# A change to a kernel

A Trainium2 kernel in Tile. Each change is traced through the code before it is run; then its result is given, and at the end why.

## The inputs

The reference program's inputs, by name, type and shape:

~~~text
L0_attn_x: float32 [4, 1024, 256]
L0_attn_wq: float32 [256, 256]
L0_attn_bq: float32 [256]
L0_attn_wk: float32 [256, 256]
L0_attn_bk: float32 [256]
L0_attn_wv: float32 [256, 256]
L0_attn_bv: float32 [256]
L0_attn_wo: float32 [256, 256]
L0_attn_bo: float32 [256]
L0_ffn_wqkv: float32 [2, 256, 1536]
L0_ffn_q_scale: float32 [2, 64]
L0_ffn_k_scale: float32 [2, 64]
L0_ffn_wo: float32 [2, 512, 256]
L0_ffn_ln_g: float32 [2, 256]
L0_ffn_ln_b: float32 [2, 256]
L0_ffn_w1: float32 [2, 256, 1364]
L0_ffn_b1: float32 [2, 1364]
L0_ffn_w2: float32 [2, 682, 256]
L0_ffn_b2: float32 [2, 256]
~~~

## The kernel

This version passes the check below. Parts that the changes do not touch are left out, as marked.

~~~python
from contextlib import ExitStack
import numpy as np
import concourse.bass as bass
import concourse.tile as tile
from concourse import mybir
from concourse._compat import with_exitstack
from concourse.masks import make_identity
F32 = mybir.dt.float32
AF = mybir.ActivationFunctionType
ALU = mybir.AluOpType
AX = mybir.AxisListType
PSUM = bass.MemoryType.PSUM
P = 128
B, T, D = 4, 1024, 256
NW = T // P
NT = B * NW
EPS = 1e-5
NEG = -1.0e30
H, HD, STRIP = 16, 16, 32
NC4 = H // 4
ONE = HD
VW = HD + 1
ASCALE = 0.25
DEPTH, LH, LD = 2, 8, 64
INNER = LH * LD
HID = 682
NF = 6
REST = HID - (NF - 1) * P
N1 = 2 * NF - 1
HALF = D // 2
GRP = 4
SEGQ, SEGK, NSEG = 2 * LH, 2 * LH + 4, 2 * LH + 8
FAST = (4, 2)
NCOL = 4 + DEPTH * (4 + N1)
@with_exitstack
def kernel_body(
# ... lines 37 to 45 left out
    rope: bass.AP,
    scales: bass.AP,
    wqkv: bass.AP,
    wlo: bass.AP,
    w1: bass.AP,
    w2: bass.AP,
    out: bass.AP,
):
    nc = tc.nc
    const = ctx.enter_context(tc.tile_pool(name="const", bufs=1))
    y_sb = const.tile([P, NT, D], F32, name="y_sb")
    keep = ctx.enter_context(tc.tile_pool(name="keep", bufs=1, space=bass.MemoryType.DRAM))
    x_keep = keep.tile([B, P, NW, D], F32, name="x_keep")
    la = ctx.enter_context(tc.tile_pool(name="la", bufs=1))
    actx = ExitStack()
    xpool = actx.enter_context(tc.tile_pool(name="xpool", bufs=2))
    xs = {}
    def load_x(b, t0, t1):
        if t0 == 0:
            xs[b] = xpool.tile([P, NW, D], F32, tag="x", name=f"x_{b}")
        nc.sync.dma_start(
            xs[b][:, t0:t1, :], x[b, t0 * P : t1 * P, :].rearrange("(t p) d -> p t d", p=P),
        )
    load_x(0, 0, NW // 2)
    load_x(0, NW // 2, NW)
    layer = {}
    def load_attn(l):
        wqkv_sb = la.tile([P, 2, 3 * INNER], F32, tag="wqkv", name=f"wqkv_{l}")
        nc.sync.dma_start(wqkv_sb, wqkv[l].rearrange("(c p) n -> p c n", p=P))
        layer.setdefault(l, {}).update(wqkv=wqkv_sb)
    def load_tab(l, i):
        if i == 0:
            sc_sb = la.tile([P, 1, 4 * LD], F32, tag="sc", name=f"sc_{l}")
            nc.sync.dma_start(sc_sb, scales[l : l + 1].partition_broadcast(P))
            layer.setdefault(l, {}).update(sc=sc_sb)
        tab = la.tile([P, GRP, 4 * LD], F32, tag=f"tab{i}", name=f"tab{i}_{l}")
        rows = rope[i * GRP * P : (i + 1) * GRP * P, :]
        nc.sync.dma_start(tab, rows.rearrange("(w p) n -> p w n", p=P))
        layer[l]["flat", i] = tab
        layer[l]["tab", i] = tab.rearrange("p w (a s d) -> p w a s d", a=2, s=2)
    def scale_tab(l, i):
        tab = layer[l]["flat", i]
        nc.gpsimd.tensor_tensor(
            tab, tab, layer[l]["sc"].to_broadcast([P, GRP, 4 * LD]), ALU.mult
        )
    def load_out(l):
        wlo_sb = la.tile([P, NC4, D], F32, tag="wlo", name=f"wlo_{l}")
        nc.sync.dma_start(wlo_sb, wlo[l].rearrange("(c p) n -> p c n", p=P))
        layer[l].update(wlo=wlo_sb)
    cols_sb = const.tile([P, NCOL], F32, name="cols_sb")
    rows_sb = const.tile([P, DEPTH, D], F32, name="rows_sb")
    ident = const.tile([P, P], F32, name="ident")
    make_identity(nc, ident)
    mhalf = const.tile([P, 16], F32, name="mhalf")
    nc.gpsimd.memset(mhalf, -0.5)
    zero = const.tile([P, 1], F32, name="zero")
    nc.gpsimd.memset(zero, 0.0)
    def masked(m, pattern, mult):
        nc.gpsimd.memset(m, 0.0)
        nc.gpsimd.affine_select(
            out=m, in_=m, compare_op=ALU.is_ge, fill=NEG, base=0, pattern=[[pattern, P]],
            channel_multiplier=mult,
        )
    mask_w = const.tile([P, 3 * P], F32, name="mask_w")
# ... lines 110 to 112 left out
    def rstd(pool, var, n, name):
        ve = pool.tile([P, NW], F32, tag="ve", name=f"ve_{name}")
        nc.vector.tensor_scalar_add(ve[:, 0:n], var, EPS)
        rs = pool.tile([P, NW], F32, tag="rs", name=f"rs_{name}")
        nc.gpsimd.tensor_tensor(rs[:, 0:n], ve[:, 0:n], mhalf[:, 0:n], ALU.pow)
        return rs
    with actx:
        aw = actx.enter_context(tc.tile_pool(name="aw", bufs=1))
        a1 = actx.enter_context(tc.tile_pool(name="a1", bufs=1))
        a2 = actx.enter_context(tc.tile_pool(name="a2", bufs=2))
        a3 = actx.enter_context(tc.tile_pool(name="a3", bufs=3))
        a5 = actx.enter_context(tc.tile_pool(name="a5", bufs=5))
        a8 = actx.enter_context(tc.tile_pool(name="a8", bufs=6))
        pat = actx.enter_context(tc.tile_pool(name="pat", bufs=3, space=PSUM))
        pas = actx.enter_context(tc.tile_pool(name="pas", bufs=3, space=PSUM))
        pa1 = actx.enter_context(tc.tile_pool(name="pa1", bufs=2, space=PSUM))
        def one(name):
            return pa1.tile([P, 512], F32, tag="one", name=name)
        mask_c = aw.tile([P, 512], F32, name="mask_c")
        nc.gpsimd.memset(mask_c, 0.0)
        masked(mask_c[:, 384:512], -1, 1)
        wq_sb = aw.tile([P, 2, D], F32, name="wq_sb")
        wk_sb = aw.tile([P, 2, D], F32, name="wk_sb")
        wv_sb = aw.tile([P, 2, D], F32, name="wv_sb")
        wo_sb = aw.tile([P, 2, D], F32, name="wo_sb")
        nc.sync.dma_start(wq_sb, wq.rearrange("(c p) n -> p c n", p=P))
        nc.sync.dma_start(wk_sb, wk.rearrange("(c p) n -> p c n", p=P))
        nc.sync.dma_start(cols_sb, cols)
        nc.sync.dma_start(wv_sb, wv.rearrange("(c p) n -> p c n", p=P))
        rows_c = aw.tile([P, 2, D], F32, name="rows_c")
        nc.sync.dma_start(rows_c, rows[0:2].partition_broadcast(P))
        nc.sync.dma_start(rows_sb, rows[2:].partition_broadcast(P))
        nc.sync.dma_start(wo_sb, wo.rearrange("(c p) n -> p c n", p=P))
        v_sb = []
        for i in range(2):
            v_sb.append(aw.tile([P, NW, H * VW + HD], F32, name=f"v_sb{i}"))
        qbuf = [aw.tile([P, T], F32, name=f"qbuf{i}") for i in range(3)]
        kbuf = [aw.tile([P, T], F32, name=f"kbuf{i}") for i in range(4)]
        nmax = []
        for i in range(NW):
            m = aw.tile([P, 4, STRIP], F32, name=f"nmax{i}")
            nmax.append(m)
        def clear():
            nc.gpsimd.memset(qbuf[1], 0.0)
            nc.gpsimd.memset(kbuf[1], 1.0)
            for v in v_sb:
                nc.gpsimd.memset(v[:, :, H * VW :], 0.0)
                nc.gpsimd.memset(
                    v[:, :, 0 : H * VW].rearrange("p k (h s) -> p k h s", s=VW)[
                        :, :, :, ONE : ONE + 1
                    ],
                    1.0,
                )
            nc.gpsimd.memset(qbuf[2], 0.0)
            for i in (2, 3):
                nc.gpsimd.memset(kbuf[i], 1.0)
        NCH = B * NC4
        UNITS_T = [(0, kt) for kt in range(4)] + [(1, kt) for kt in range(8)]
        UNITS_M = (
# ... lines 172 to 174 left out
        NU = 12
        WARM = 26
        LAG = 2
        stats, xnTs, qTms, dense, avs_, mxs = {}, {}, {}, {}, {}, {}
        qTs, kTs = (lambda n: qbuf[n % 3]), (lambda n: kbuf[n % 4])
        def norm(b, t0=0, t1=NW):
            if t0 == 0:
                xnTs[b] = a1.tile([P, 2, T], F32, tag="xnT", name=f"xnT_{b}")
            mv = a5.tile([P, NW, 2], F32, tag="mv", name=f"mv_{b}_{t0}")
            for t in range(t0, t1):
                st = a2.tile([P, 6], F32, tag="st", name=f"st_{b}_{t}")
                nc.vector.bn_stats(st, xs[b][:, t, :])
                nc.vector.bn_aggr(mv[:, t, :], st)
            rs = rstd(a5, mv[:, t0:t1, 1], t1 - t0, f"a{b}_{t0}")
            for t in range(t0, t1):
                stats[b, "t", t] = (mv[:, t, 0:1], rs[:, t - t0 : t - t0 + 1])
        def prep_x(b, t2):
            for t in (2 * t2, 2 * t2 + 1):
                xn = a3.tile([P, D], F32, tag="xn", name=f"xn_{b}_{t}")
                mean, rs = stats.pop((b, "t", t))
                nc.vector.tensor_scalar(xn, xs[b][:, t, :], mean, rs, ALU.subtract, ALU.mult)
                stats[b, "xn", t] = xn
        def prep_a(b, t2):
            pt = one(f"pxn_{b}_{t2}")
            for i in range(2):
                xn = stats.pop((b, "xn", 2 * t2 + i))
                for c in range(2):
                    o = c * 256 + i * P
                    nc.tensor.transpose(pt[:, o : o + P], xn[:, c * P : (c + 1) * P], ident)
            nc.scalar.copy(
                xnTs[b][:, :, t2 * 256 : (t2 + 1) * 256], pt.rearrange("p (c n) -> p c n", c=2)
            )
        def prep_b(b, t2):
            pv = one(f"pv_{b}_{t2}")
            for i in range(2):
                t = 2 * t2 + i
                for c in range(2):
                    nc.tensor.matmul(
                        pv[:, i * D : (i + 1) * D], lhsT=xnTs[b][:, c, t * P : (t + 1) * P],
                        rhs=wv_sb[:, c, :], start=(c == 0), stop=(c == 1),
                    )
            for i in range(2):
                nc.vector.tensor_tensor(
                    v_sb[b % 2][:, 2 * t2 + i, 0 : H * VW].rearrange("p (h s) -> p h s", s=VW)[
                        :, :, 0:HD
                    ],
                    pv[:, i * D : (i + 1) * D].rearrange("p (h d) -> p h d", h=H),
                    rows_c[:, 0, :].rearrange("p (h d) -> p h d", h=H),
                    ALU.add,
                )
            xb = xs[b][:, 2 * t2 : 2 * t2 + 2, :]
            nc.gpsimd.tensor_tensor(
                xb, xb, rows_c[:, 1:2, :].to_broadcast([P, 2, D]), ALU.add
            )
        def project(b, d, which, h):
            if h == 0:
                dense[b, d, which] = a1.tile(
                    [P, T], F32, tag=f"dense{which}", name=f"dense{which}_{b}_{d}"
                )
            dst, wt = dense[b, d, which], (wq_sb, wk_sb)[which]
            pp = one(f"pp_{b}_{d}_{which}_{h}")
            ts = slice(h * 256, (h + 1) * 256)
            for k in range(2):
                nc.tensor.matmul(
                    pp[:, 0:256], lhsT=wt[:, k, d * P : (d + 1) * P], rhs=xnTs[b][:, k, ts],
                    start=(k == 0), stop=(k == 1),
                )
            nc.scalar.activation(
                dst[:, ts], pp[:, 0:256], AF.Identity,
                bias=cols_sb[:, which * 2 + d : which * 2 + d + 1],
            )
        def spread(n, h, kq=nc.sync):
            b, c = divmod(n, NC4)
            ts = slice(h * 512, (h + 1) * 512)
            for which, dst in enumerate((qTs(n), kTs(n))):
                for j in range(4):
                    r = (c % 2) * 64 + j * HD
                    (kq if which else nc.sync).dma_start(
                        dst[STRIP * j : STRIP * j + HD, ts],
                        dense[b, c // 2, which][r : r + HD, ts],
                    )
        def pair(n, u, pr):
# ... lines 257 to 259 left out
            th = () if first else range(4) if final else (2 * pr, 2 * pr + 1)
            sh = () if final else range(4) if first else (2 - 2 * pr, 3 - 2 * pr)
            def bank(pool, h):
                p, tag = ((pat, "t"), (pas, "s"))[pool]
                return p.tile([P, 512], F32, tag=tag, name=f"{'ts'[pool]}_{n}_{u}_{h}")
            todo = []
            if th:
                qb, kt = UNITS_T[u]
                c0 = max(0, kt * P - qb * 512)
                ts = {h: bank(final and h % 2, h) for h in th}
                for j, h in enumerate(th):
                    r = slice(32 * h, 32 * h + 32)
                    todo.append((j, 0, ts[h][:, c0:512], kTs(n)[r, kt * P : (kt + 1) * P],
                                 qTms[n][r, qb * 512 + c0 : (qb + 1) * 512]))
            if sh:
# ... lines 275 to 277 left out
                w = k1 - k0
                diag = k1 == (i + 1) * P and piece == i // 4
                ss = {h: bank(not (first and h % 2), h) for h in sh}
                for j, h in enumerate(sh):
                    r = slice(32 * h, 32 * h + 32)
                    todo.append((j, 1, ss[h][:, 0:w], qTs(n + 1)[r, i * P : (i + 1) * P],
                                 kTs(n + 1)[r, k0:k1]))
            for j, _, o, lhsT, rhs in sorted(todo, key=lambda x: x[:2]):
                nc.tensor.matmul(o, lhsT=lhsT, rhs=rhs, start=True, stop=True)
            if sh:
                if i >= 4 and piece == 0 and pr == 0:
                    mxs[n + 1, i] = a5.tile([P, 4, 2], F32, tag="mx", name=f"mx_{n + 1}_{i}")
                for h in sh:
                    if i >= 4:
                        acc = mxs[n + 1, i][:, h, piece : piece + 1]
                    else:
                        acc = nmax[i][:, h, ONE : ONE + 1]
                    if diag:
                        junk = a2.tile([P, 512], F32, tag="junk", name=f"junk_{n}_{u}_{h}")
                        nc.vector.tensor_tensor_reduce(
                            out=junk[:, 0:w], in0=ss[h][:, 0:w], in1=mask_c[:, 512 - w : 512],
                            scale=1.0, scalar=-3.0e38, op0=ALU.add, op1=ALU.max, accum_out=acc,
                        )
                    else:
                        nc.vector.tensor_reduce(acc, ss[h][:, 0:w], AX.X, ALU.max)
                if piece and (pr or first):
                    nc.vector.tensor_reduce(
                        nmax[i][:, :, ONE], mxs.pop((n + 1, i)), AX.X, ALU.max
                    )
            for h in th:
                if h % 2 == 0:
                    et = a8.tile([P, 2, 512], F32, tag="et", name=f"et_{n}_{u}_{h}")
                nc.scalar.activation(et[:, h % 2, c0:512], ts[h][:, c0:512], AF.Exp, scale=ASCALE)
                if h % 2 == 0:
                    continue
                if kt >= 4 * qb:
                    d = et[:, :, c0 : c0 + P]
                    nc.gpsimd.affine_select(
                        out=d, in_=d, compare_op=ALU.is_ge, fill=0.0, base=0,
                        pattern=[[0, 2], [1, P]], channel_multiplier=-1,
                    )
                if h == 1:
                    avs_[n, u] = ([], c0)
                avs_[n, u][0].append(et)
        def put_maxima(n, qb):
            if qb == 0:
                qTms[n] = a2.tile([P, T], F32, tag="qTm", name=f"qTm_{n}")
            pm = one(f"pm_{n}_{qb}")
            for i in range(4):
                nc.tensor.transpose(
                    pm[:, i * P : (i + 1) * P],
                    nmax[4 * qb + i].rearrange("p j s -> p (j s)"), ident,
                )
            qs = slice(qb * 512, (qb + 1) * 512)
            nc.vector.tensor_tensor(qTms[n][:, qs], qTs(n)[:, qs], pm, ALU.subtract)
        def products(n, u):
            qb, kt = UNITS_T[u]
            b, c = divmod(n, NC4)
            if kt == 0:
                avs_[n, "acc"] = one(f"av_{n}_{qb}")
            av = avs_[n, "acc"]
            ets, c0 = avs_.pop((n, u))
            for j in range(4):
                nc.tensor.matmul(
                    av[32 * j : 32 * j + 32, c0:512],
                    lhsT=v_sb[b % 2][:, kt, VW * (4 * c + j) : VW * (4 * c + j) + STRIP],
                    rhs=ets[j // 2][:, j % 2, c0:512],
                    start=(kt == 0), stop=(kt == 4 * qb + 3),
                )
            if kt == 4 * qb + 3:
                avs = a2.tile([P, 512], F32, tag="avs", name=f"avs_{n}_{qb}")
                nc.scalar.copy(avs, av)
                avs_[n, "out", qb] = avs
        def put_out(n, qb):
            b, c = divmod(n, NC4)
            avs = avs_.pop((n, "out", qb))
            po = one(f"po_{n}_{qb}")
            for i in range(4):
                nc.tensor.transpose(po[:, i * P : (i + 1) * P], avs[:, i * P : (i + 1) * P], ident)
            po4 = po.rearrange("p (t j s) -> p t j s", t=4, j=4)
            rec = a2.tile([P, 4, 4, 1], F32, tag="rec", name=f"rec_{n}_{qb}")
            nc.vector.reciprocal(rec, po4[:, :, :, ONE : ONE + 1])
            t0 = b * NW + 4 * qb
            nc.vector.tensor_tensor(
                y_sb[:, t0 : t0 + 4, c * 64 : (c + 1) * 64].rearrange(
                    "p t (j d) -> p t j d", j=4
                ),
                po4[:, :, :, 0:HD], rec.to_broadcast([P, 4, 4, HD]), ALU.mult,
            )
        oTs = {}
        def out_a(b, t2):
            pt = one(f"pot_{b}_{t2}")
            for i in range(2):
                for c in range(2):
                    o = (2 * i + c) * P
                    nc.tensor.transpose(
                        pt[:, o : o + P], y_sb[:, b * NW + 2 * t2 + i, c * P : (c + 1) * P], ident
                    )
            oTs[b, t2] = a2.tile([P, 2, 2, P], F32, tag="oT", name=f"oT_{b}_{t2}")
            nc.scalar.copy(oTs[b, t2].rearrange("p i c n -> p (i c n)"), pt)
        def out_b(b, t2):
            pr = one(f"pr_{b}_{t2}")
            oT = oTs.pop((b, t2))
            for i in range(2):
                for c in range(2):
                    nc.tensor.matmul(
                        pr[:, i * D : (i + 1) * D], lhsT=oT[:, i, c, :], rhs=wo_sb[:, c, :],
                        start=(c == 0), stop=(c == 1),
                    )
            t0 = 2 * t2
            xt = xs[b][:, t0 : t0 + 2, :]
            nc.vector.tensor_tensor(xt, pr.rearrange("p (i d) -> p i d", i=2), xt, ALU.add)
            mv = a2.tile([P, 2, 2], F32, tag="mvo", name=f"mvo_{b}_{t2}")
            for i in range(2):
                st = a2.tile([P, 6], F32, tag="sto", name=f"sto_{b}_{t2}_{i}")
                nc.vector.bn_stats(st, xs[b][:, t0 + i, :])
                nc.vector.bn_aggr(mv[:, i, :], st)
            rs = rstd(a2, mv[:, :, 1], 2, f"o{b}_{t2}")
            stats[b, t2] = (mv, rs)
        def out_c(b, t2):
            mv, rs = stats.pop((b, t2))
            for i in range(2):
                t = 2 * t2 + i
                nc.vector.tensor_scalar(
                    y_sb[:, b * NW + t, :], xs[b][:, t, :], mv[:, i, 0:1], rs[:, i : i + 1],
                    ALU.subtract, ALU.mult,
                )
            if t2 == 3:
                nc.sync.dma_start(x_keep[b], xs.pop(b))
                if b + 2 < B:
                    load_x(b + 2, 0, NW)
        def fillers(n):
            b, c = divmod(n, NC4)
            f = [[] for _ in range(NU)]
            def put(u, fn, *a):
                f[u].append((fn, a))
            def spreads(u, h):
                put(u, spread, n + 2, h)
                put(u, spread, n + 3, h)
            def outs(ob, t2, u):
                put(u, out_a, ob, t2)
                put(u + 1, out_b, ob, t2)
                if u + 2 < NU:
                    put(u + 2, out_c, ob, t2)
            def quarters(pb, d, first, *slots):
                for i, u in enumerate(slots):
                    put(u, project, pb, d, (first + i) % 2, (first + i) // 2)
            put(1, put_maxima, n, 1)
            if n >= 1:
                put(2, put_out, n - 1, 1)
            more = b + 1 < B
            if c == 0:
                if b == 0:
                    put(0, prep_b, 0, 2)
                    put(3, prep_b, 0, 3)
                    quarters(0, 1, 1, 2, 4, 5, 6, 7, 8, 9)
                    spreads(6, 0)
                else:
                    put(0, out_c, b - 1, 1)
                    quarters(b, 1, 4, 0, 7, 8, 9)
                    spreads(3, 0)
                    outs(b - 1, 2, 3)
                    outs(b - 1, 3, 5)
                spreads(9, 1)
            if c == 1 and more:
                for t2, u in enumerate((3, 5, 7, 9)):
                    put((0, 3, 5, 7)[t2], norm, b + 1, 2 * t2, 2 * t2 + 2)
                    put(u - 1, prep_x, b + 1, t2)
                    put(u, prep_a, b + 1, t2)
                    put(u + 1, prep_b, b + 1, t2)
            if c == 2 and more:
                quarters(b + 1, 0, 0, 0, 3, 4, 5, 6, 7, 8, 9)
                spreads(5, 0)
                spreads(9, 1)
            if c == 3:
                if more:
                    quarters(b + 1, 1, 0, 0, 3, 4, 5)
                put(6, put_out, n, 0)
                if n + 1 < NCH:
                    put(7, put_maxima, n + 1, 0)
                outs(b, 0, 8)
                outs(b, 1, 10)
            else:
                if c != 1:
                    put(10, put_maxima, n + 1, 0)
                put(11, put_out, n, 0)
            return f
        with tc.manual_schedule(
            engines={
# ... lines 467 to 469 left out
        ):
            warm = one("warm")
            for _ in range(WARM):
                nc.tensor.matmul(warm[:, 0:P], lhsT=ident, rhs=ident, start=True, stop=True)
            nc.gpsimd.memset(qbuf[0], 0.0)
            nc.gpsimd.memset(kbuf[0], 1.0)
            norm(0, 0, NW // 2)
            for m in nmax:
                nc.gpsimd.memset(m, 0.0)
            for t2 in range(2):
                prep_x(0, t2)
                prep_a(0, t2)
            for i in range(4):
                project(0, 0, i % 2, i // 2)
            spread(0, 0, nc.scalar)
            norm(0, NW // 2, NW)
            for t2 in range(2, 4):
                prep_x(0, t2)
                prep_a(0, t2)
            clear()
            for i in range(2):
                project(0, 0, i, 2)
            for n in range(-1, NCH):
                if n >= 0:
                    f = fillers(n)
                else:
                    f = [[] for _ in range(NU)]
                    f[0] = [(project, (0, 0, i, 3)) for i in range(2)]
                    f[0] += [(spread, (0, 1, nc.scalar)), (spread, (1, 0)), (spread, (1, 1))]
                    f[3] = [(load_x, (1, 0, NW))]
                    f[5] = [(put_maxima, (0, 0))]
                    f[7] = [(prep_b, (0, 0))]
                    f[9] = [(prep_b, (0, 1))]
                    f[11] = [(project, (0, 1, 0, 0))]
                if n == 1:
# ... lines 505 to 511 left out
                for u in range(NU):
                    pair(n, u, 0)
                    m, w = (n, u - LAG) if u >= LAG else (n - 1, u - LAG + NU)
                    if m >= 0:
                        products(m, w)
                    if n % NC4 == 1 and u == 8:
                        put_maxima(n + 1, 0)
                    pair(n, u, 1)
                    for fn, a in f[u]:
                        fn(*a)
            for w in range(LAG, 0, -1):
                products(NCH - 1, NU - w)
            out_c(B - 1, 1)
            put_out(NCH - 1, 1)
            for fn in (out_a, out_b, out_c):
                for t2 in (2, 3):
                    fn(B - 1, t2)
    lw = ctx.enter_context(tc.tile_pool(name="lw", bufs=1))
    f1 = ctx.enter_context(tc.tile_pool(name="f1", bufs=1))
    f2 = ctx.enter_context(tc.tile_pool(name="f2", bufs=2))
    f3 = ctx.enter_context(tc.tile_pool(name="f3", bufs=3))
    f4 = ctx.enter_context(tc.tile_pool(name="f4", bufs=4))
    f5 = ctx.enter_context(tc.tile_pool(name="f5", bufs=5))
    ps = ctx.enter_context(tc.tile_pool(name="ps", bufs=8, space=PSUM))
    def one(name):
        return ps.tile([P, 512], F32, tag="one", name=name)
    NG = NW // GRP
# ... lines 539 to 543 left out
    N = len(wins)
    state, ffn = {}, {}
    ring_sb = f1.tile([P, 3 * NSEG * P + 2 * 4 * P], F32, name="ring_sb")
    ring = ring_sb[:, 0 : 3 * NSEG * P].rearrange("p (s k n) -> p s k n", s=3, k=NSEG)
    edges = ring_sb[:, 3 * NSEG * P :].rearrange("p (b k n) -> p b k n", b=2, k=4)
    turned = f1.tile([P, NSEG, 4, 32], F32, name="turned")
    nc.gpsimd.memset(turned, 0.0)
    def fast(n):
        return n < FAST[0] or n >= N - FAST[1]
    def load_ffn(l):
        w1_sb = lw.tile([P, 2, N1 * P], F32, tag="w1", name=f"w1_{l}")
        nc.sync.dma_start(w1_sb, w1[l].rearrange("(c p) n -> p c n", p=P))
        c0 = 4 + l * (4 + N1)
        layer[l].update(
            w1=w1_sb, lg=cols_sb[:, c0 : c0 + 2], lb=cols_sb[:, c0 + 2 : c0 + 4],
            b1=cols_sb[:, c0 + 4 : c0 + 4 + N1],
        )
    def load_ffn2(l):
        w2_sb = lw.tile([P, NF, D], F32, tag="w2", name=f"w2_{l}")
        nc.sync.dma_start(w2_sb, w2[l].rearrange("(c p) n -> p c n", p=P))
        layer[l].update(w2=w2_sb)
    def ytile(n):
        _, b, _, w = wins[n]
        return b * NW + w
    def transposed(n):
        G, b, l, w = wins[n]
        t = ytile(n)
        pt = one(f"py_{n}")
        for c in range(2):
            nc.tensor.transpose(pt[:, c * P : (c + 1) * P], y_sb[:, t, c * P : (c + 1) * P], ident)
        hT = f2.tile([P, 2, P + 1], F32, tag="hT", name=f"hT_{n}")
# ... lines 575 to 579 left out
        edge = f4.tile([P, 1], F32, tag="edge", name=f"edge_{n}")
# ... lines 581 to 583 left out
    def qkv(n):
# ... lines 585 to 587 left out
        wt, tab5 = layer[l]["wqkv"], layer[l]["tab", w // GRP]
# ... lines 589 to 595 left out
        m2 = f1.tile([P, 2, INNER], F32, tag="m2", name=f"m2_{n}")
        rot = f2.tile([P, 2, INNER], F32, tag="rot", name=f"rot_{n}")
        m3 = f1.tile([P, 2, INNER], F32, tag="m3", name=f"m3_{n}")
# ... lines 599 to 612 left out
        last = w % GRP == GRP - 1
        vt = (f3 if last else f5).tile(
# ... lines 615 to 618 left out
    def rotate(n):
        rot = state[n, "rot"]
        m2, m3 = state.pop((n, "m"))
        ss = f2.tile([P, 2 * LH], F32, tag="ss", name=f"ss_{n}")
# ... lines 623 to 626 left out
        rn = f2.tile([P, 2 * LH, 1], F32, tag="rn", name=f"rn_{n}")
# ... lines 628 to 631 left out
    def before(n):
        G, b, l, w = wins[n]
        if w % GRP == 0:
            return edges[:, b % 2], True
        return ring[:, n % 3, SEGK:NSEG], n % 3 == 2
    def settle(n):
        G, b, l, w = wins[n]
        own = state.pop((n, "vt"))
        if w == 0:
            state[n, "blocks"] = [(1, own)]
        else:
            behind = before(n)[1]
            state[n, "blocks"] = [(1 - behind, own), (int(behind), state[b, "kv"])]
        state[b, "kv"] = own
# ... lines 646 to 676 left out
    def turn(n):
        rot = state.pop((n, "rot"))
        for a, k in ((0, SEGQ), (1, SEGK)):
            pt = one(f"pt{a}_{n}")
            for i in range(4):
                nc.tensor.transpose(
                    pt[:, i * P : (i + 1) * P], rot[:, a, i * P : (i + 1) * P], ident
                )
            copy = nc.vector.tensor_copy if a else nc.scalar.copy
            copy(ring[:, (n + 1) % 3, k : k + 4], pt.rearrange("p (c n) -> p c n", c=4))
        settle(n)
    def keep_edge(n):
        G, b, l, w = wins[n]
        if w % GRP == GRP - 1 and w + 1 < NW:
            nc.scalar.copy(edges[:, b % 2], ring[:, (n + 1) % 3, SEGK:NSEG])
    def scores(n, g):
# ... lines 693 to 695 left out
        lo, m0 = (P if w == 0 else 0), (P if w and behind else 0)
        if g == 0:
            for k in ("nmx", "sum", "rsum"):
                state[n, k] = f2.tile([P, LH], F32, tag=f"l{k}", name=f"l{k}_{n}")
# ... lines 700 to 716 left out
        e = f4.tile([P, 4, 2 * P], F32, tag="e", name=f"e_{n}_{g}")
# ... lines 718 to 733 left out
    def scale_e(n, g):
        lo = P if wins[n][3] == 0 else 0
        sums, rsum, e = state[n, "sum"], state[n, "rsum"], state[n, "e", g]
        hs = slice(4 * g, 4 * g + 4)
        nc.vector.reciprocal(rsum[:, hs], sums[:, hs])
        for i in range(4):
            h = 4 * g + i
            nc.gpsimd.tensor_scalar(
                e[:, i, lo:], e[:, i, lo:], rsum[:, h : h + 1], 1.0, ALU.mult, ALU.mult
            )
    def turn_e(n, c):
        lo = P if wins[n][3] == 0 else 0
# ... lines 746 to 753 left out
        dst = ring[:, n % 3, 4 * c : 4 * c + 4].rearrange("p (a b) n -> p a (b n)", a=2)[:, :, lo:]
        copy = nc.scalar.copy if c % 2 else nc.vector.tensor_copy
        copy(dst, pe.rearrange("p (a n) -> p a n", a=2)[:, :, lo:])
    def weigh(n, c):
# ... lines 758 to 760 left out
        po, eT = state[n, "po"], ring[:, n % 3]
# ... lines 762 to 769 left out
        if c == 3:
            oT = f2.tile([P, 4, P], F32, tag="loT", name=f"loT_{n}")
            nc.scalar.copy(oT.rearrange("p c n -> p (c n)"), po)
            state[n, "oT"] = oT
    def attend(n):
        G, b, l, w = wins[n]
        oT, wt = state.pop((n, "oT")), layer[l]["wlo"]
# ... lines 777 to 788 left out
        t0 = t - GRP + 1
        if w < GRP:
            hs = f4.tile([P, GRP, HALF], F32, tag="hs", name=f"hs_{G}")
# ... lines 792 to 798 left out
        if w + 1 < NW:
            nxt = f4.tile([P, GRP, HALF], F32, tag="hs", name=f"hsn_{G}")
            nc.sync.dma_start(nxt[0:1, 0, :], y_sb[P - 1 : P, t, HALF:D])
            ffn[l, b, "hs"] = nxt
        if l == DEPTH - 1:
            xr = f1.tile([P, GRP, D], F32, tag="xr", name=f"xr_{G}")
            nc.sync.dma_start(xr, x_keep[b, :, t0 - b * NW : t0 - b * NW + GRP, :])
            ffn[G, "xr"] = xr
    def f_norm(G):
        l, b, g = groups[G]
        t0 = b * NW + GRP * g
        hs = ffn[G, "hs"]
        mv = f2.tile([P, GRP, 2], F32, tag="fmv", name=f"fmv_{G}")
        for i in range(GRP):
            st = f3.tile([P, 2, 6], F32, tag="fst", name=f"fst_{G}_{i}")
            nc.vector.bn_stats(st[:, 0, :], y_sb[:, t0 + i, 0:HALF])
            nc.vector.bn_stats(st[:, 1, :], hs[:, i, :])
            nc.vector.bn_aggr(mv[:, i, :], st.rearrange("p a n -> p (a n)"))
        ffn[G, "mv"] = (mv, rstd(f2, mv[:, :, 1], GRP, f"f{G}"))
    def f_hn(G):
        l, b, g = groups[G]
        t0 = b * NW + GRP * g
        hs = ffn.pop((G, "hs"))
        mv, rs = ffn.pop((G, "mv"))
        for i in range(GRP):
            hn = f4.tile([P, D], F32, tag="hn", name=f"hn_{G}_{i}")
# ... lines 825 to 836 left out
    def f_turn(G):
# ... lines 838 to 845 left out
        hnT = f1.tile([P, 2, GRP * P], F32, tag="hnT", name=f"hnT_{G}")
# ... lines 847 to 852 left out
        act = f1.tile([P, NF, GRP * P], F32, tag="act", name=f"act_{G}")
        nc.gpsimd.memset(act[64:P, NF - 1, :], 0.0)
        ffn[G, "act"] = act
    def f_up(G, f):
        l, b, g = groups[G]
        hnT, act, wt, b1 = ffn[G, "hnT"], ffn[G, "act"], layer[l]["w1"], layer[l]["b1"]
# ... lines 859 to 867 left out
        ge = f2.tile([P, GRP * P], F32, tag="ge", name=f"ge_{G}_{f}")
# ... lines 869 to 882 left out
        act, wt = ffn[G, "act"], layer[l]["w2"]
        t0 = b * NW + GRP * g
# ... lines 885 to 898 left out
    F_PLAN = {
# ... lines 900 to 903 left out
    F_END = max(F_PLAN)
    def f_start(G):
        sooner = 6 if G == 0 else 3 if G == len(groups) - 1 else 0
        return 3 * (GRP * G + GRP + 3) + 2 - sooner
    def feed(n, place):
        for G in range(len(groups)):
            i = 3 * n + place - f_start(G)
            for fn, *a in F_PLAN.get(i, []):
                fn(G, *a)
            if G == len(groups) // DEPTH - 1:
                if i == 14:
                    load_ffn(1)
                if i == 17:
                    load_ffn2(1)
# ... lines 918 to 927 left out
        def at(n, late, soon):
            return [w for w in range(N) if w + (soon if fast(w) else late) == n]
# ... lines 930 to 982 left out
def kernel(**inputs):
# ... lines 984 to 987 left out
    def hidden(w):
        w = w.reshape(*w.shape[:-1], 2, HID)
        full = w[..., : HID - REST]
        rest = np.concatenate([w[..., HID - REST :], np.zeros((*w.shape[:-1], P // 2 - REST), f)], -1)
        flat = lambda v: v.reshape(*v.shape[:-2], -1)
        return np.concatenate([flat(full), flat(rest)], -1)
    def columns(v):
        return v.reshape(-1, P).T
# ... lines 996 to 998 left out
    qs, ks = g["ffn_q_scale"], g["ffn_k_scale"]
# ... lines 1000 to 1018 left out
    args = [
        nc.dram_tensor(k, a.shape, mybir.dt.from_np(a.dtype), kind="ExternalInput").ap()
        for k, a in arrays.items()
    ]
    args.append(nc.dram_tensor("out_0_dram", (B, T, D), F32, kind="ExternalOutput").ap())
# ... lines 1024 to 1028 left out
~~~

## The check

Each version is built for the chip and then run in the instruction-level simulator with its race detector on. The run must end, and the outputs must be finite and agree with the reference within bounds. A version can fail by a data race, a semaphore race, a deadlock, NaN or inf, wrong values, a read of memory that it has not written, or a refusal by the build. The simulator fills memory that was never written with NaN and refuses most reads of bytes that still belong to an earlier tile. Tile gives a tile its slot at its first write; tiles of one tag take their slots in the order in which the code first writes them, while other ready work may be reordered; a deadlock over slots is found when the kernel is built.

## Change 1, to the kernel above

~~~diff
--- before.py
+++ after.py
@@ -56,6 +56,7 @@
     y_sb = const.tile([P, NT, D], F32, name="y_sb")
     keep = ctx.enter_context(tc.tile_pool(name="keep", bufs=1, space=bass.MemoryType.DRAM))
     x_keep = keep.tile([B, P, NW, D], F32, name="x_keep")
+    keep4 = ctx.enter_context(tc.tile_pool(name="keep4", bufs=4, space=bass.MemoryType.DRAM))
     la = ctx.enter_context(tc.tile_pool(name="la", bufs=1))
     actx = ExitStack()
     xpool = actx.enter_context(tc.tile_pool(name="xpool", bufs=2))
@@ -146,15 +147,14 @@
         v_sb = []
         for i in range(2):
             v_sb.append(aw.tile([P, NW, H * VW + HD], F32, name=f"v_sb{i}"))
-        qbuf = [aw.tile([P, T], F32, name=f"qbuf{i}") for i in range(3)]
+        qbuf = [aw.tile([P, T], F32, name=f"qbuf{i}") for i in range(4)]
         kbuf = [aw.tile([P, T], F32, name=f"kbuf{i}") for i in range(4)]
-        nmax = []
-        for i in range(NW):
-            m = aw.tile([P, 4, STRIP], F32, name=f"nmax{i}")
-            nmax.append(m)
+        nmax = aw.tile([P, 2, STRIP], F32, name="nmax")
+        xturn = aw.tile([P, GRP, 2, 4, 32], F32, name="xturn")
+        oT = aw.tile([P, 2, T], F32, name="oT")
         def clear():
             nc.gpsimd.memset(qbuf[1], 0.0)
-            nc.gpsimd.memset(kbuf[1], 1.0)
+            nc.gpsimd.memset(kbuf[1], -1.0)
             for v in v_sb:
                 nc.gpsimd.memset(v[:, :, H * VW :], 0.0)
                 nc.gpsimd.memset(
@@ -163,9 +163,9 @@
                     ],
                     1.0,
                 )
-            nc.gpsimd.memset(qbuf[2], 0.0)
             for i in (2, 3):
-                nc.gpsimd.memset(kbuf[i], 1.0)
+                nc.gpsimd.memset(qbuf[i], 0.0)
+                nc.gpsimd.memset(kbuf[i], -1.0)
         NCH = B * NC4
         UNITS_T = [(0, kt) for kt in range(4)] + [(1, kt) for kt in range(8)]
         UNITS_M = (
@@ -175,11 +175,17 @@
         NU = 12
         WARM = 26
         LAG = 2
-        stats, xnTs, qTms, dense, avs_, mxs = {}, {}, {}, {}, {}, {}
-        qTs, kTs = (lambda n: qbuf[n % 3]), (lambda n: kbuf[n % 4])
+        stats, xnTs, dense, avs_, mxs = {}, {}, {}, {}, {}
+        qTs, kTs = (lambda n: qbuf[n % 4]), (lambda n: kbuf[n % 4])
+        def strips(o, lhsT, rhs, k):
+            for r in range(0, P, STRIP):
+                nc.tensor.matmul(
+                    o[r : r + STRIP], lhsT=lhsT[:, r : r + STRIP], rhs=rhs,
+                    start=(k == 0), stop=(k == 1), skip_group_check=True,
+                )
         def norm(b, t0=0, t1=NW):
             if t0 == 0:
-                xnTs[b] = a1.tile([P, 2, T], F32, tag="xnT", name=f"xnT_{b}")
+                xnTs[b] = a1.tile([P, NW, 2, P], F32, tag="xnT", name=f"xnT_{b}")
             mv = a5.tile([P, NW, 2], F32, tag="mv", name=f"mv_{b}_{t0}")
             for t in range(t0, t1):
                 st = a2.tile([P, 6], F32, tag="st", name=f"st_{b}_{t}")
@@ -192,26 +198,43 @@
             for t in (2 * t2, 2 * t2 + 1):
                 xn = a3.tile([P, D], F32, tag="xn", name=f"xn_{b}_{t}")
                 mean, rs = stats.pop((b, "t", t))
-                nc.vector.tensor_scalar(xn, xs[b][:, t, :], mean, rs, ALU.subtract, ALU.mult)
+                (nc.gpsimd if b else nc.vector).tensor_scalar(
+                    xn, xs[b][:, t, :], mean, rs, ALU.subtract, ALU.mult
+                )
                 stats[b, "xn", t] = xn
         def prep_a(b, t2):
             pt = one(f"pxn_{b}_{t2}")
             for i in range(2):
                 xn = stats.pop((b, "xn", 2 * t2 + i))
                 for c in range(2):
-                    o = c * 256 + i * P
+                    o = (2 * i + c) * P
                     nc.tensor.transpose(pt[:, o : o + P], xn[:, c * P : (c + 1) * P], ident)
             nc.scalar.copy(
-                xnTs[b][:, :, t2 * 256 : (t2 + 1) * 256], pt.rearrange("p (c n) -> p c n", c=2)
-            )
+                xnTs[b][:, 2 * t2 : 2 * t2 + 2].rearrange("p t c n -> p (t c n)"), pt
+            )
+        def turn_x(b, g, i):
+            for t in (2 * i, 2 * i + 1):
+                nc.vector.transpose(
+                    xturn[:, t].rearrange("p c j r -> p (c j r)"), stats.pop((b, "xn", GRP * g + t))
+                )
+            if i == 0:
+                return
+            dst = xnTs[b][:, GRP * g : GRP * g + GRP].rearrange("p t c n -> p (t c) n")
+            src = xturn.rearrange("p t c j r -> p (t c) j r")
+            for d in range(4):
+                for a in range(4):
+                    j = (a + d) % 4
+                    nc.sync.dma_start(
+                        dst[32 * j : 32 * j + 32, :, 32 * a : 32 * a + 32],
+                        src[32 * a : 32 * a + 32, :, j, :],
+                    )
         def prep_b(b, t2):
             pv = one(f"pv_{b}_{t2}")
             for i in range(2):
                 t = 2 * t2 + i
                 for c in range(2):
-                    nc.tensor.matmul(
-                        pv[:, i * D : (i + 1) * D], lhsT=xnTs[b][:, c, t * P : (t + 1) * P],
-                        rhs=wv_sb[:, c, :], start=(c == 0), stop=(c == 1),
+                    strips(
+                        pv[:, i * D : (i + 1) * D], xnTs[b][:, t, c, :], wv_sb[:, c, :], c
                     )
             for i in range(2):
                 nc.vector.tensor_tensor(
@@ -235,9 +258,9 @@
             pp = one(f"pp_{b}_{d}_{which}_{h}")
             ts = slice(h * 256, (h + 1) * 256)
             for k in range(2):
-                nc.tensor.matmul(
-                    pp[:, 0:256], lhsT=wt[:, k, d * P : (d + 1) * P], rhs=xnTs[b][:, k, ts],
-                    start=(k == 0), stop=(k == 1),
+                strips(
+                    pp[:, 0:256], wt[:, k, d * P : (d + 1) * P],
+                    xnTs[b][:, 2 * h : 2 * h + 2, k, :], k,
                 )
             nc.scalar.activation(
                 dst[:, ts], pp[:, 0:256], AF.Identity,
@@ -270,7 +293,7 @@
                 for j, h in enumerate(th):
                     r = slice(32 * h, 32 * h + 32)
                     todo.append((j, 0, ts[h][:, c0:512], kTs(n)[r, kt * P : (kt + 1) * P],
-                                 qTms[n][r, qb * 512 + c0 : (qb + 1) * 512]))
+                                 qTs(n)[r, qb * 512 + c0 : (qb + 1) * 512]))
             if sh:
                 i, piece = UNITS_M[u]
                 k0 = piece * 512
@@ -279,7 +302,7 @@
                 diag = k1 == (i + 1) * P and piece == i // 4
                 ss = {h: bank(not (first and h % 2), h) for h in sh}
                 for j, h in enumerate(sh):
-                    r = slice(32 * h, 32 * h + 32)
+                    r = slice(32 * h, 32 * h + HD)
                     todo.append((j, 1, ss[h][:, 0:w], qTs(n + 1)[r, i * P : (i + 1) * P],
                                  kTs(n + 1)[r, k0:k1]))
             for j, _, o, lhsT, rhs in sorted(todo, key=lambda x: x[:2]):
@@ -291,7 +314,7 @@
                     if i >= 4:
                         acc = mxs[n + 1, i][:, h, piece : piece + 1]
                     else:
-                        acc = nmax[i][:, h, ONE : ONE + 1]
+                        acc = nmax[:, 0, 4 * h + i : 4 * h + i + 1]
                     if diag:
                         junk = a2.tile([P, 512], F32, tag="junk", name=f"junk_{n}_{u}_{h}")
                         nc.vector.tensor_tensor_reduce(
@@ -302,7 +325,7 @@
                         nc.vector.tensor_reduce(acc, ss[h][:, 0:w], AX.X, ALU.max)
                 if piece and (pr or first):
                     nc.vector.tensor_reduce(
-                        nmax[i][:, :, ONE], mxs.pop((n + 1, i)), AX.X, ALU.max
+                        nmax[:, 1, i - 4 : 16 : 4], mxs.pop((n + 1, i)), AX.X, ALU.max
                     )
             for h in th:
                 if h % 2 == 0:
@@ -320,71 +343,68 @@
                     avs_[n, u] = ([], c0)
                 avs_[n, u][0].append(et)
         def put_maxima(n, qb):
-            if qb == 0:
-                qTms[n] = a2.tile([P, T], F32, tag="qTm", name=f"qTm_{n}")
-            pm = one(f"pm_{n}_{qb}")
-            for i in range(4):
-                nc.tensor.transpose(
-                    pm[:, i * P : (i + 1) * P],
-                    nmax[4 * qb + i].rearrange("p j s -> p (j s)"), ident,
-                )
-            qs = slice(qb * 512, (qb + 1) * 512)
-            nc.vector.tensor_tensor(qTms[n][:, qs], qTs(n)[:, qs], pm, ALU.subtract)
-        def products(n, u):
+            mt = a2.tile([P, STRIP], F32, tag="mt", name=f"mt_{n}_{qb}")
+            nc.vector.transpose(mt, nmax[:, qb, :])
+            way = keep4.tile([4 * GRP, P], F32, tag="way", name=f"way_{n}_{qb}")
+            for a in range(4):
+                nc.sync.dma_start(
+                    way[:, 32 * a : 32 * a + 32], mt[32 * a : 32 * a + 4 * GRP, :]
+                )
+            nc.sync.dma_start(
+                qTs(n)[ONE:P:STRIP, qb * 512 : (qb + 1) * 512],
+                way.rearrange("(j i) x -> j (i x)", j=4),
+            )
+        def products(n, u, part=None):
             qb, kt = UNITS_T[u]
             b, c = divmod(n, NC4)
-            if kt == 0:
+            if kt == 0 and part != 1:
                 avs_[n, "acc"] = one(f"av_{n}_{qb}")
             av = avs_[n, "acc"]
-            ets, c0 = avs_.pop((n, u))
+            ets, c0 = avs_[n, u]
+            mid = (c0 + 512) // 2
+            lo, hi = ((c0, 512), (c0, mid), (mid, 512))[0 if part is None else 1 + part]
             for j in range(4):
                 nc.tensor.matmul(
-                    av[32 * j : 32 * j + 32, c0:512],
+                    av[32 * j : 32 * j + 32, lo:hi],
                     lhsT=v_sb[b % 2][:, kt, VW * (4 * c + j) : VW * (4 * c + j) + STRIP],
-                    rhs=ets[j // 2][:, j % 2, c0:512],
-                    start=(kt == 0), stop=(kt == 4 * qb + 3),
-                )
+                    rhs=ets[j // 2][:, j % 2, lo:hi],
+                    start=(kt == 0), stop=(kt == 4 * qb + 3), skip_group_check=True,
+                )
+            if part == 0:
+                return
+            del avs_[n, u]
             if kt == 4 * qb + 3:
                 avs = a2.tile([P, 512], F32, tag="avs", name=f"avs_{n}_{qb}")
                 nc.scalar.copy(avs, av)
                 avs_[n, "out", qb] = avs
         def put_out(n, qb):
+            t1 = a2.tile([P, 16, 32], F32, tag="t1", name=f"t1_{n}_{qb}")
+            nc.vector.transpose(t1.rearrange("p q s -> p (q s)"), avs_.pop((n, "out", qb)))
+            rec = a2.tile([P, 16, 1], F32, tag="rec", name=f"rec_{n}_{qb}")
+            nc.vector.reciprocal(rec, t1[:, :, ONE : ONE + 1])
+            nc.gpsimd.tensor_tensor(
+                t1[:, :, 0:HD], t1[:, :, 0:HD], rec.to_broadcast([P, 16, HD]), ALU.mult
+            )
+            avs_[n, "t1", qb] = t1
+        def put_oT(n, qb):
             b, c = divmod(n, NC4)
-            avs = avs_.pop((n, "out", qb))
-            po = one(f"po_{n}_{qb}")
-            for i in range(4):
-                nc.tensor.transpose(po[:, i * P : (i + 1) * P], avs[:, i * P : (i + 1) * P], ident)
-            po4 = po.rearrange("p (t j s) -> p t j s", t=4, j=4)
-            rec = a2.tile([P, 4, 4, 1], F32, tag="rec", name=f"rec_{n}_{qb}")
-            nc.vector.reciprocal(rec, po4[:, :, :, ONE : ONE + 1])
-            t0 = b * NW + 4 * qb
-            nc.vector.tensor_tensor(
-                y_sb[:, t0 : t0 + 4, c * 64 : (c + 1) * 64].rearrange(
-                    "p t (j d) -> p t j d", j=4
-                ),
-                po4[:, :, :, 0:HD], rec.to_broadcast([P, 4, 4, HD]), ALU.mult,
-            )
-        oTs = {}
-        def out_a(b, t2):
-            pt = one(f"pot_{b}_{t2}")
+            t3 = a2.tile([P, 512], F32, tag="t3", name=f"t3_{n}_{qb}")
+            nc.vector.transpose(t3, avs_.pop((n, "t1", qb)).rearrange("p q s -> p (q s)"))
+            for j in range(4):
+                r = (c % 2) * 64 + j * HD
+                nc.sync.dma_start(
+                    oT[r : r + HD, c // 2, qb * 512 : (qb + 1) * 512],
+                    t3[STRIP * j : STRIP * j + HD, :],
+                )
+        def out_b(b, t2):
+            pr = one(f"pr_{b}_{t2}")
+            t0 = 2 * t2
             for i in range(2):
                 for c in range(2):
-                    o = (2 * i + c) * P
-                    nc.tensor.transpose(
-                        pt[:, o : o + P], y_sb[:, b * NW + 2 * t2 + i, c * P : (c + 1) * P], ident
+                    strips(
+                        pr[:, i * D : (i + 1) * D], oT[:, c, (t0 + i) * P : (t0 + i + 1) * P],
+                        wo_sb[:, c, :], c,
                     )
-            oTs[b, t2] = a2.tile([P, 2, 2, P], F32, tag="oT", name=f"oT_{b}_{t2}")
-            nc.scalar.copy(oTs[b, t2].rearrange("p i c n -> p (i c n)"), pt)
-        def out_b(b, t2):
-            pr = one(f"pr_{b}_{t2}")
-            oT = oTs.pop((b, t2))
-            for i in range(2):
-                for c in range(2):
-                    nc.tensor.matmul(
-                        pr[:, i * D : (i + 1) * D], lhsT=oT[:, i, c, :], rhs=wo_sb[:, c, :],
-                        start=(c == 0), stop=(c == 1),
-                    )
-            t0 = 2 * t2
             xt = xs[b][:, t0 : t0 + 2, :]
             nc.vector.tensor_tensor(xt, pr.rearrange("p (i d) -> p i d", i=2), xt, ALU.add)
             mv = a2.tile([P, 2, 2], F32, tag="mvo", name=f"mvo_{b}_{t2}")
@@ -398,7 +418,8 @@
             mv, rs = stats.pop((b, t2))
             for i in range(2):
                 t = 2 * t2 + i
-                nc.vector.tensor_scalar(
+                last = b == B - 1 and t2 >= 2
+                (nc.vector if last and i else nc.gpsimd).tensor_scalar(
                     y_sb[:, b * NW + t, :], xs[b][:, t, :], mv[:, i, 0:1], rs[:, i : i + 1],
                     ALU.subtract, ALU.mult,
                 )
@@ -415,17 +436,21 @@
                 put(u, spread, n + 2, h)
                 put(u, spread, n + 3, h)
             def outs(ob, t2, u):
-                put(u, out_a, ob, t2)
-                put(u + 1, out_b, ob, t2)
+                put(u, out_b, ob, t2)
                 if u + 2 < NU:
                     put(u + 2, out_c, ob, t2)
             def quarters(pb, d, first, *slots):
                 for i, u in enumerate(slots):
                     put(u, project, pb, d, (first + i) % 2, (first + i) // 2)
-            put(1, put_maxima, n, 1)
             if n >= 1:
                 put(2, put_out, n - 1, 1)
+                put(3, put_oT, n - 1, 1)
             more = b + 1 < B
+            if n + 1 < NCH:
+                put(4, put_maxima, n + 1, 0)
+                put(11, put_maxima, n + 1, 1)
+            put(6, put_out, n, 0)
+            put(7, put_oT, n, 0)
             if c == 0:
                 if b == 0:
                     put(0, prep_b, 0, 2)
@@ -434,33 +459,29 @@
                     spreads(6, 0)
                 else:
                     put(0, out_c, b - 1, 1)
-                    quarters(b, 1, 4, 0, 7, 8, 9)
-                    spreads(3, 0)
-                    outs(b - 1, 2, 3)
-                    outs(b - 1, 3, 5)
+                    quarters(b, 1, 4, 0, 2, 4, 5)
+                    spreads(1, 0)
+                    outs(b - 1, 2, 6)
+                    outs(b - 1, 3, 7)
                 spreads(9, 1)
             if c == 1 and more:
-                for t2, u in enumerate((3, 5, 7, 9)):
-                    put((0, 3, 5, 7)[t2], norm, b + 1, 2 * t2, 2 * t2 + 2)
-                    put(u - 1, prep_x, b + 1, t2)
-                    put(u, prep_a, b + 1, t2)
-                    put(u + 1, prep_b, b + 1, t2)
+                for t2, u in enumerate((1, 3, 5, 7)):
+                    put(u - 1, norm, b + 1, 2 * t2, 2 * t2 + 2)
+                    put(u + 1, prep_x, b + 1, t2)
+                    put(u + 2, turn_x, b + 1, t2 // 2, t2 % 2)
+                put(10, prep_b, b + 1, 0)
+                put(11, prep_b, b + 1, 1)
             if c == 2 and more:
-                quarters(b + 1, 0, 0, 0, 3, 4, 5, 6, 7, 8, 9)
+                quarters(b + 1, 0, 0, 0, 1, 2, 4, 6, 7, 8, 9)
                 spreads(5, 0)
                 spreads(9, 1)
+                put(10, prep_b, b + 1, 2)
             if c == 3:
                 if more:
-                    quarters(b + 1, 1, 0, 0, 3, 4, 5)
-                put(6, put_out, n, 0)
-                if n + 1 < NCH:
-                    put(7, put_maxima, n + 1, 0)
-                outs(b, 0, 8)
-                outs(b, 1, 10)
-            else:
-                if c != 1:
-                    put(10, put_maxima, n + 1, 0)
-                put(11, put_out, n, 0)
+                    quarters(b + 1, 1, 0, 0, 2, 4, 6)
+                    put(3, prep_b, b + 1, 3)
+                outs(b, 0, 9)
+                outs(b, 1, 11)
             return f
         with tc.manual_schedule(
             engines={
@@ -472,10 +493,9 @@
             for _ in range(WARM):
                 nc.tensor.matmul(warm[:, 0:P], lhsT=ident, rhs=ident, start=True, stop=True)
             nc.gpsimd.memset(qbuf[0], 0.0)
-            nc.gpsimd.memset(kbuf[0], 1.0)
+            nc.gpsimd.memset(kbuf[0], -1.0)
             norm(0, 0, NW // 2)
-            for m in nmax:
-                nc.gpsimd.memset(m, 0.0)
+            nc.gpsimd.memset(nmax, 0.0)
             for t2 in range(2):
                 prep_x(0, t2)
                 prep_a(0, t2)
@@ -489,6 +509,7 @@
             clear()
             for i in range(2):
                 project(0, 0, i, 2)
+            on_pe = (project, prep_b, out_b)
             for n in range(-1, NCH):
                 if n >= 0:
                     f = fillers(n)
@@ -497,10 +518,10 @@
                     f[0] = [(project, (0, 0, i, 3)) for i in range(2)]
                     f[0] += [(spread, (0, 1, nc.scalar)), (spread, (1, 0)), (spread, (1, 1))]
                     f[3] = [(load_x, (1, 0, NW))]
-                    f[5] = [(put_maxima, (0, 0))]
+                    f[4] = [(put_maxima, (0, 0))]
                     f[7] = [(prep_b, (0, 0))]
                     f[9] = [(prep_b, (0, 1))]
-                    f[11] = [(project, (0, 1, 0, 0))]
+                    f[11] = [(project, (0, 1, 0, 0)), (put_maxima, (0, 1))]
                 if n == 1:
                     load_attn(0)
                     load_tab(0, 0)
@@ -512,18 +533,21 @@
                 for u in range(NU):
                     pair(n, u, 0)
                     m, w = (n, u - LAG) if u >= LAG else (n - 1, u - LAG + NU)
+                    apart = 0 <= n < NCH - 1 and not any(fn in on_pe for fn, _ in f[u])
+                    apart = apart and UNITS_T[w][1] > 0
                     if m >= 0:
-                        products(m, w)
-                    if n % NC4 == 1 and u == 8:
-                        put_maxima(n + 1, 0)
+                        products(m, w, 0 if apart else None)
                     pair(n, u, 1)
+                    if m >= 0 and apart:
+                        products(m, w, 1)
                     for fn, a in f[u]:
                         fn(*a)
             for w in range(LAG, 0, -1):
                 products(NCH - 1, NU - w)
             out_c(B - 1, 1)
             put_out(NCH - 1, 1)
-            for fn in (out_a, out_b, out_c):
+            put_oT(NCH - 1, 1)
+            for fn in (out_b, out_c):
                 for t2 in (2, 3):
                     fn(B - 1, t2)
     lw = ctx.enter_context(tc.tile_pool(name="lw", bufs=1))
~~~

### Trace

1. Hunks in order.
- `keep4`: a DRAM pool with 4 buffers.
- `qbuf` 3→4. One `nmax` [P,2,32] replaces eight tiles. `xturn` and `oT` are new. `kbuf` fill 1.0→-1.0.
- `qTs` becomes modulo 4. `strips` splits a matmul into four 32-column tiles. `xnT` is now [P,NW,2,P].
- `prep_x` goes to GpSimd for b>0. `prep_a` column order changes. `turn_x` is new. `prep_b` and `project` use `strips`.
- `pair`: T reads `qTs(n)`, M uses 16 rows, and `acc` columns move.
- `put_maxima`: Vector transpose, DRAM `way`, DMA into row 16.
- `products` is split by `part`. `put_out`, `put_oT`, `out_b` and `out_c` are rewritten.
- The plan slots in `fillers`, the start, the main loop and the tail change.

2. Does the space still fit? The attention phase grows by `qbuf` 4096, `oT` 8192, `xturn` 4096, t1 and t3 8192 and about 512 small, and loses qTm 8192, `nmax` 4096 and the oT tag 4096. That is about +8.5 KiB.
- Summed: const 37120, la 25600, xpool 16384, aw 76032, a1 16384, a2 about 17100, a3 3072, a5 about 800, a8 24576. The total is about 217070 bytes.
- The Trainium skill's SBUF page gives 224 KiB active and about 208 KiB (212992) usable, which this exceeds by about 4 KiB.
- The second phase of the passing kernel calibrates that figure. Const and la are 62720, ring 40960, turned 12288, w1 and w2 17408, hT 2064, m2/rot/m3 16384, e 16384, loT 4096, hs 8192, xr 4096, hn 4096, hnT 4096, act 12288, ge 4096. That is 209168 before `vt` (eight slots in f3 and f5, shape left out).
- If a `vt` holds its 512 values, eight add 16384, giving about 225550. The build therefore admits more than 217070, and the 208 KiB figure does not bind here.

3. Is the maximum subtracted correctly? `nc.vector.transpose(mt, nmax[:, qb, :])` gives mt[32a+s, x] = nmax[32a+x, qb, s], with s = 4h+i.
- `way[:, 32a : 32a+32]` takes rows s 0..15 from each a. `"(j i) x -> j (i x)"` then yields head j, query i*128+x.
- The target `ONE:P:STRIP` is partitions 16, 48, 80, 112, four rows of 512. The step is in dim 0, and both sides have shape [4,512].
- Row 16 of `kbuf` is -1, so the product is qk - max. Rows 17..31 of all four q buffers are zero: 0 is memset separately, 1, 2 and 3 in `clear`.
- For i≥4, `i - 4 : 16 : 4` names 4h+i-4, the same layout.

4. Could stale maxima in row 16 spoil the next maxima? Buffer n%4 still holds the row of n-4, but the M matmul reads only `32 * h + HD` rows, 0..15 of a strip. The T read of chunk n comes after `put_maxima(n, 0)` at u=4 of n-1 and `put_maxima(n, 1)` at u=11, both traced before `pair(n, 0, 0)`. The first chunk has f[4] and f[11]. The last skips both through `n + 1 < NCH`.
- `UNITS_M` is left out. The passing code reads half 0 at unit 5, and unit 4 suffices if units 0..3 hold i=0..3. No printed line contradicts that.

5. Is `way` ordered as DRAM? Four writes and one read go through one tile, so Tile places the completion wait, as it does for `x_keep`. Each `way` is read in the call that writes it.

6. Does `turn_x` transpose correctly? Block (c,j) of partition group a gives xturn[32a+y, t, c, j, x] = xn[32a+x, 128c+32j+y]. The DMA sends it to partition 32j+y, column 32a+x. Pieces are [32,8,32] on both sides, and the 16 pairs (d,a) cover every (j,a).
- The prep_x calls are at u=2,4,6,8 and the turns at 3,5,7,9, so at most two `xn` are live of three slots. `xturn` is rewritten at u=7 under a tracked wait on the u=5 DMAs.
- `prep_b(b+1, 0)` at u=10 adds the bias to xs after the last `prep_x` at u=8. The old xnT is last read by `project` at u=5 of c=0, before the slot's new first write.

7. Do the `strips` accumulate safely? Per half, k=0 writes four quadrants with start, then k=1 adds. The PSUM page says a first matmul clears its bank times its quadrants; in `prep_b` half 0 is finished before half 1 starts, and cleared bits leave data alone. Every strip has K=128, so no two row tiles meet in one bank.
- In `project` the moving operand is [P,2,128] against output [32,256]: 256 columns each. Whether the builder compares dims is not shown.

8. Does splitting `products` exhaust slots? At a split unit, et tiles live at `pair(n, u, 1)` are two of u-2, two of u-1 and two of u: six, with `a8` at bufs=6. Part 1 then frees u-2 before `pair(n, u+1, 0)` takes one, so the count is exactly enough.
- Splits need kt>0, so `start` is false on both parts. For c0=128 the ranges are 128:320 and 320:512. The pair is deleted only after part 1, and the copy follows at kt=3 or 7.
- `one` has two slots: the accumulator, plus one filler tile consumed within its own function.

9. Is the output path complete before it is read? Unit 3 ends at u=5; `put_out(n, 0)` is at 6 and `put_oT` at 7. Unit 11 ends at u=1; the calls are at 2 and 3. t1 = [32j+x, q, s] divides by s=16, and the second transpose returns [32j+s, query].
- Rows (c%2)*64+16j in chunk c//2 match wo's `(c p)` order.
- `out_b(b,0)` at c=3 u=9 and `out_b(b,1)` at u=11 follow the last half-0 write. `out_b(b-1, 2)` and `(b-1, 3)` at u=6,7 follow `put_oT` at 3. The next batch first overwrites half 0 at u=7, after its readers.
- The tail calls `put_oT(NCH - 1, 1)` before `out_b`.

10. Are projections ready before `spread`? In c=2, h=0,1 are done by u=4 (spread at 5), and h=3 at u=9 is placed ahead of `spreads(9, 1)`. In c=0 with b>0, h=0,1 come from c=3, so `spreads(1, 0)` is fed; h=2,3 end by u=5. `spread(n+3)` reuses buffer (n-1)%4, whose T reads are all earlier.

11. Are the moved operations legal? GpSimd gets SBUF operands only: xs, xn, y_sb, t1, rec and pointer scalars. The 32×32 Vector transposes have sides that are multiples of 32, SBUF to SBUF. `mvo` holds at most two results between `out_b` and `out_c`, matching bufs=2.

12. Nothing found breaks a value, an order or a slot count. The riskiest new access is the row-16 DMA through `way` into `qTs(n)`. It is closed by `put(11, put_maxima, n + 1, 1)` ahead of the next chunk and by the 16-row slice in the M matmuls. What remains uncertain is the left-out `UNITS_M` and the builder's view of the 3-D moving operand. The version is expected to pass.

Verdict before the run: it passes the check (chance of passing: 77 in 100).

### Result

The version passed the check. It also gave the right result on a Trainium2 chip.

## Why change 1 passed

A near version read memory that it had not written, or went out of bounds:

~~~text
RuntimeError: Attempt to read data for psum tensor av_1_0_1370 (id: 197) accessed memory that's potentially conflicting with
  - av_0_1_933 (line 131, id: 123)
~~~

From that version to this one:

~~~diff
--- before.py
+++ after.py
@@ -199,5 +199,7 @@
                 xn = a3.tile([P, D], F32, tag="xn", name=f"xn_{b}_{t}")
                 mean, rs = stats.pop((b, "t", t))
-                nc.vector.tensor_scalar(xn, xs[b][:, t, :], mean, rs, ALU.subtract, ALU.mult)
+                (nc.gpsimd if b else nc.vector).tensor_scalar(
+                    xn, xs[b][:, t, :], mean, rs, ALU.subtract, ALU.mult
+                )
                 stats[b, "xn", t] = xn
         def prep_a(b, t2):
@@ -356,5 +358,5 @@
             qb, kt = UNITS_T[u]
             b, c = divmod(n, NC4)
-            if kt == 0:
+            if kt == 0 and part != 1:
                 avs_[n, "acc"] = one(f"av_{n}_{qb}")
             av = avs_[n, "acc"]
@@ -417,5 +419,6 @@
             for i in range(2):
                 t = 2 * t2 + i
-                nc.vector.tensor_scalar(
+                last = b == B - 1 and t2 >= 2
+                (nc.vector if last and i else nc.gpsimd).tensor_scalar(
                     y_sb[:, b * NW + t, :], xs[b][:, t, :], mv[:, i, 0:1], rs[:, i : i + 1],
                     ALU.subtract, ALU.mult,
@@ -460,5 +463,5 @@
                     spreads(1, 0)
                     outs(b - 1, 2, 6)
-                    outs(b - 1, 3, 8)
+                    outs(b - 1, 3, 7)
                 spreads(9, 1)
             if c == 1 and more:
@@ -473,9 +476,9 @@
                 spreads(5, 0)
                 spreads(9, 1)
-                put(3, prep_b, b + 1, 2)
-                put(11, prep_b, b + 1, 3)
+                put(10, prep_b, b + 1, 2)
             if c == 3:
                 if more:
                     quarters(b + 1, 1, 0, 0, 2, 4, 6)
+                    put(3, prep_b, b + 1, 3)
                 outs(b, 0, 9)
                 outs(b, 1, 11)
@@ -532,4 +535,5 @@
                     m, w = (n, u - LAG) if u >= LAG else (n - 1, u - LAG + NU)
                     apart = 0 <= n < NCH - 1 and not any(fn in on_pe for fn, _ in f[u])
+                    apart = apart and UNITS_T[w][1] > 0
                     if m >= 0:
                         products(m, w, 0 if apart else None)
~~~

The most fragile place is `products`, cut in two by `part`. At kt=0 it also takes a new accumulator, and its matmuls carry `start=(kt == 0)`.

The near version had `if kt == 0:` and no test on kt for `apart`. In chunk 1 at u=2 no filler is in `on_pe`, so unit 0 was split at `mid` = 256. Part 0 wrote columns 0:256 of one tile; part 1 called `one(...)` again and wrote 256:512 of another. Unit 1 has c0=128, so columns 0:128 of the second tile were never written. The message names exactly that pair: `av_1_0` read over bytes of `av_0_1`. The reading instruction is not named; `nc.scalar.copy(avs, av)` is likely, or the first accumulating matmul. In chunk 0, `project` at u=2 and u=6 keeps both kt=0 units whole, so chunk 1 is the first to fail.

Here `apart = apart and UNITS_T[w][1] > 0` keeps every kt=0 unit whole, and `part != 1` bars a second tile. The second guard alone would not do by the Trainium skill's PSUM page: part 1's start clears the bits of the whole bank in its quadrants, so unit 1 would overwrite columns 128:256 instead of adding (not run). The deciding rule, that most reads of a tile's bytes are refused while those bytes still belong to an earlier tile, comes from the check's description and the message.

The trace in hindsight. Step 8 decided it: "Splits need kt>0, so `start` is false on both parts." It names the guard, but not the second tile that the near version took, and step 12 ranked the row-16 DMA as riskiest instead.

Step 6 is false for b=0: "The old xnT is last read by `project` at u=5 of c=0". There `quarters(0, 1, 1, 2, 4, 5, 6, 7, 8, 9)` makes it u=9, still before `turn_x` writes at c=1, u=5.

Step 2's sums recount, but its ceiling rested on a guessed `vt` shape; the result settles that the build takes about 217070 bytes, above the page's roughly 208 KiB. Step 4 rested on the left-out `UNITS_M`; step 7 left the 3-D moving operand open. The pass settles the latter.

To carry over. When an accumulating matmul is split into column parts, check the first unit: each part must use the PSUM tile in which later matmuls add to its columns, and a second start in the same bank and quadrants must not clear bits that later matmuls need.
